# A change to a kernel

A Trainium2 kernel in Tile for eight cores. Each change is traced through the code before it is run; then its result is given, and at the end why.

## The reference

~~~python
import numpy as np
import jax
import jax.numpy as jnp
def _softmax(x, axis=-1):
    return jax.nn.softmax(x, axis=axis)
def _gelu(x):
    return jax.nn.gelu(x, approximate=True)
def _silu(x):
    return jax.nn.silu(x)
def _sigmoid(x):
    return jax.nn.sigmoid(x)
def _layernorm(x, axis=-1, eps=1e-05):
    m = jnp.mean(x, axis=axis, keepdims=True)
    v = jnp.var(x, axis=axis, keepdims=True)
    return (x - m) / jnp.sqrt(v + eps)
def _scatter_add(tgt, idx, src, axis=0):
    return tgt.at[idx].add(src)
def _segment_sum(src, seg, n):
    return jax.ops.segment_sum(src, seg, n)
kernel_name = 'mk_adaln_d1_jaxref_r8_ed8d82'
def setup_float32(seed: int=0):
    np.random.seed(seed)
    _w = jnp.asarray
    def _L0_attn_setup():
        import math
        import jax, jax.numpy as jnp
        import numpy as np
        B, T, E, H = (2, 256, 256, 16)
        D = E // H
        def _alibi_slopes(n):
            start = 2.0 ** (-2.0 ** (-(math.log2(n) - 3)))
            return np.array([start * start ** i for i in range(n)], dtype=np.float32)
        key = jax.random.key(0)
        ks = jax.random.split(key, 5)
        w_scale = 0.02
        return {'x': jax.random.normal(ks[0], (B, T, E), dtype=jnp.float32), 'Wq': jax.random.normal(ks[1], (E, E), dtype=jnp.float32) * w_scale, 'bq': jnp.zeros((E,), jnp.float32), 'Wk': jax.random.normal(ks[2], (E, E), dtype=jnp.float32) * w_scale, 'bk': jnp.zeros((E,), jnp.float32), 'Wv': jax.random.normal(ks[3], (E, E), dtype=jnp.float32) * w_scale, 'bv': jnp.zeros((E,), jnp.float32), 'Wo': jax.random.normal(ks[4], (E, E), dtype=jnp.float32) * w_scale, 'bo': jnp.zeros((E,), jnp.float32), 'slopes': jnp.asarray(_alibi_slopes(H))}
    _L0_attn_in = _L0_attn_setup()
    def _L0_ffn_setup():
        import jax, jax.numpy as jnp
        import numpy as np
        TOP_K = 4
        NUM_EXPERTS = 16
        key = jax.random.key(0)
        ks = jax.random.split(key, 6)
        B, S, H, I, E = (2, 128, 256, 224, NUM_EXPERTS)
        return {'x': jax.random.normal(ks[0], (B, S, H), dtype=jnp.float32), 'router_w': jax.random.normal(ks[1], (E, H), dtype=jnp.float32) * 0.02, 'expert_bias': jnp.zeros((E,), dtype=jnp.float32), 'gate_proj': jax.random.normal(ks[2], (E, H, I), dtype=jnp.float32) * 0.02, 'up_proj': jax.random.normal(ks[3], (E, H, I), dtype=jnp.float32) * 0.02, 'down_proj': jax.random.normal(ks[4], (E, I, H), dtype=jnp.float32) * 0.02}
    _L0_ffn_in = _L0_ffn_setup()
    _L0_c = _w((lambda *s: np.random.randn(*s).astype(np.float32) * 0.05)(1, 256))
    _L0_wmod = _w((lambda *s: np.random.randn(*s).astype(np.float32) * 0.05)(256, 6 * 256) * 256 ** (-0.5))
    _d = {'L0_attn_x': _L0_attn_in['x'], 'L0_attn_Wq': _L0_attn_in['Wq'], 'L0_attn_bq': _L0_attn_in['bq'], 'L0_attn_Wk': _L0_attn_in['Wk'], 'L0_attn_bk': _L0_attn_in['bk'], 'L0_attn_Wv': _L0_attn_in['Wv'], 'L0_attn_bv': _L0_attn_in['bv'], 'L0_attn_Wo': _L0_attn_in['Wo'], 'L0_attn_bo': _L0_attn_in['bo'], 'L0_attn_slopes': _L0_attn_in['slopes'], 'L0_ffn_router_w': _L0_ffn_in['router_w'], 'L0_ffn_expert_bias': _L0_ffn_in['expert_bias'], 'L0_ffn_gate_proj': _L0_ffn_in['gate_proj'], 'L0_ffn_up_proj': _L0_ffn_in['up_proj'], 'L0_ffn_down_proj': _L0_ffn_in['down_proj'], 'L0_c': _L0_c, 'L0_wmod': _L0_wmod}
    _x0 = _d['L0_attn_x']
    _d['L0_attn_x'] = jax.random.normal(jax.random.fold_in(jax.random.key(0), 1), (1, 1024, 256), dtype=_x0.dtype)
    del _x0
    return _d
def reference_float32(L0_attn_x, L0_attn_Wq, L0_attn_bq, L0_attn_Wk, L0_attn_bk, L0_attn_Wv, L0_attn_bv, L0_attn_Wo, L0_attn_bo, L0_attn_slopes, L0_ffn_router_w, L0_ffn_expert_bias, L0_ffn_gate_proj, L0_ffn_up_proj, L0_ffn_down_proj, L0_c, L0_wmod):
    def _L0_attn_ref(x, Wq, bq, Wk, bk, Wv, bv, Wo, bo, slopes):
        import math
        import jax, jax.numpy as jnp
        import numpy as np
        B, T, E, H = (2, 256, 256, 16)
        D = E // H
        def _alibi_slopes(n):
            start = 2.0 ** (-2.0 ** (-(math.log2(n) - 3)))
            return np.array([start * start ** i for i in range(n)], dtype=np.float32)
        b, t, e = x.shape
        h, d = (H, e // H)
        scaling = d ** (-0.5)
        q = (jnp.einsum('bte,fe->btf', x, Wq) + bq) * scaling
        k = jnp.einsum('bte,fe->btf', x, Wk) + bk
        v = jnp.einsum('bte,fe->btf', x, Wv) + bv
        q = q.reshape(b, t, h, d)
        k = k.reshape(b, t, h, d)
        v = v.reshape(b, t, h, d)
        scores = jnp.einsum('bihd,bjhd->bhij', q, k)
        pos = jnp.arange(t)
        alibi = -jnp.abs(pos[None, :] - pos[:, None]).astype(scores.dtype)
        scores = scores + slopes[:, None, None] * alibi
        probs = jax.nn.softmax(scores.astype(jnp.float32), axis=-1).astype(scores.dtype)
        out = jnp.einsum('bhij,bjhd->bihd', probs, v).reshape(b, t, e)
        return jnp.einsum('bte,fe->btf', out, Wo) + bo
    def _L0_ffn_ref(x, router_w, expert_bias, gate_proj, up_proj, down_proj):
        import jax, jax.numpy as jnp
        import numpy as np
        TOP_K = 4
        NUM_EXPERTS = 16
        logits = jnp.einsum('bsh,eh->bse', x, router_w) + expert_bias
        scores = jax.nn.softmax(logits, axis=-1)
        top_w, top_idx = jax.lax.top_k(scores, TOP_K)
        top_w = top_w / jnp.sum(top_w, axis=-1, keepdims=True)
        g = jnp.einsum('bsh,khe->bske', x, gate_proj)
        u = jnp.einsum('bsh,khe->bske', x, up_proj)
        act = jax.nn.silu(g) * u
        out = jnp.einsum('bske,keh->bskh', act, down_proj)
        sel = jnp.take_along_axis(out, top_idx[..., None], axis=2)
        return jnp.sum(sel * top_w[..., None], axis=2)
    x = L0_attn_x
    mod = (_silu(L0_c) @ L0_wmod).reshape(L0_c.shape[0], 6, 1, -1)
    sa, ca, ga, sb, cb, gb = (mod[:, 0], mod[:, 1], mod[:, 2], mod[:, 3], mod[:, 4], mod[:, 5])
    ga = (2 * (ga >= 0) - 1) * jnp.maximum(jnp.abs(ga), 0.25)
    gb = (2 * (gb >= 0) - 1) * jnp.maximum(jnp.abs(gb), 0.25)
    h = _layernorm(x, axis=-1) * (1 + ca) + sa
    x = x + ga * _L0_attn_ref(h, L0_attn_Wq, L0_attn_bq, L0_attn_Wk, L0_attn_bk, L0_attn_Wv, L0_attn_bv, L0_attn_Wo, L0_attn_bo, L0_attn_slopes)
    h = _layernorm(x, axis=-1) * (1 + cb) + sb
    x = x + gb * _L0_ffn_ref(h, L0_ffn_router_w, L0_ffn_expert_bias, L0_ffn_gate_proj, L0_ffn_up_proj, L0_ffn_down_proj)
    return x
_drawn_inputs = setup_float32
def setup_float32(seed=0):
    import zlib
    import numpy as np
    out = dict(_drawn_inputs(seed))
    spreads = {'L0_attn_bq': (0.0, 0.8),
     'L0_attn_bk': (0.0, 0.8),
     'L0_attn_bv': (0.0, 0.8),
     'L0_attn_bo': (0.0, 0.331),
     'L0_ffn_expert_bias': (0.0, 0.8)}
    factors = {'L0_attn_Wq': 8.0,
     'L0_attn_Wk': 8.0,
     'L0_attn_Wv': 8.0,
     'L0_attn_Wo': 6.051,
     'L0_attn_slopes': 8.0,
     'L0_ffn_router_w': 8.0,
     'L0_ffn_gate_proj': 8.0,
     'L0_ffn_up_proj': 8.0,
     'L0_ffn_down_proj': 8.0}
    for name, (base, spread) in spreads.items():
        noise = np.random.default_rng([zlib.crc32(name.encode()), seed]).standard_normal(out[name].shape)
        drawn = base * np.exp(spread * noise) if base else spread * noise
        out[name] = jnp.asarray(drawn.astype(out[name].dtype))
    for name, factor in factors.items():
        out[name] = (out[name] * factor).astype(out[name].dtype)
    return out
def setup_inputs():
    return {k: jnp.asarray(v).astype(jnp.bfloat16) for k, v in setup_float32(0).items()}
def reference(**inputs):
    out = reference_float32(**{k: v.astype(jnp.float32) for k, v in inputs.items()})
    return jax.tree.map(lambda v: v.astype(jnp.bfloat16), out)
~~~

## The kernel

This version passes the check below.

~~~python
import contextlib
import numpy as np
import concourse.bass as bass
from concourse import mybir
from concourse.replica_groups import get_cc_xor_peer_info
BF = mybir.dt.bfloat16
F32 = mybir.dt.float32
HF = mybir.dt.float16
ACT = mybir.ActivationFunctionType
ALU = mybir.AluOpType
SHIFT = 48.0
def input_shard_spec():
    return {}
def _tables():
    p = np.arange(128)
    ident = np.eye(128, dtype=np.float32)
    negabs = -np.abs(p[:, None] - p[None, :]).astype(np.float32)
    d = p % 32
    mq = np.zeros((128, 128), np.float32)
    mq[d < 16] = 1.0
    mq[d == 16] = -4.0 * np.arange(128)
    mq[(d == 17) | (d == 18)] = 4.0
    mq[d == 19] = -4.0 * SHIFT
    gm = np.zeros((128, 128), np.float32)
    cs = np.zeros((128, 4), np.float32)
    for h in range(16):
        gm[h, (h % 4) * 32:(h % 4) * 32 + 32] = 1.0
        cs[h, h // 4] = 1.0
    cst = np.concatenate([ident, gm, cs, negabs, mq], axis=1).astype(np.float16)
    mk = np.zeros((8, 128, 8, 128), np.float32)
    lo = np.arange(128, dtype=np.float32)
    for pid in range(8):
        for k in range(8):
            jb = (pid + k) % 8
            s = float(np.sign(pid - jb))
            mk[pid, d < 16, k, :] = 1.0
            mk[pid, d == 16, k, :] = s
            mk[pid, d == 17, k, :] = s * (jb - pid) * 128.0
            mk[pid, d == 18, k, :] = s * lo
            mk[pid, d == 19, k, :] = 1.0
    return cst, mk.reshape(8 * 128, 1024).astype(np.float16)
def kernel(tc, ins, outs):
    nc = tc.nc
    out = outs[0]
    V, S, G, T = nc.vector, nc.scalar, nc.gpsimd, nc.tensor
    x = ins["L0_attn_x"]
    cst_np, mk_np = _tables()
    cst_d = nc.inline_tensor(cst_np, name="cst_tab")
    mk_d = nc.inline_tensor(mk_np, name="mk_tab")
    es = contextlib.ExitStack()
    sb = es.enter_context(tc.sbuf_pool(name="sb", bufs=1))
    pp = es.enter_context(tc.psum_pool(name="pp", bufs=1))
    Sb = [pp.tile([128, 2, 512], F32, name=f"S{i}") for i in range(2)]
    Ob = pp.tile([128, 512], F32, name="O")
    Pj = [pp.tile([128, 512], F32, name=f"J{i}") for i in range(2)]
    Tb = pp.tile([128, 512], F32, name="Tr")
    rot = {"j": 0, "s": 0, "p": 0}
    def nxt(key, lst):
        rot[key] += 1
        return lst[rot[key] % len(lst)]
    def trv(dt):
        return Tb[:].bitcast(dt)
    def st(shape, dt, name):
        return sb.tile(shape, dt, name=name)
    xt = [st([128, 256], BF, f"xt{k}") for k in range(8)]
    ccol = st([128, 2], BF, "ccol")
    wm = st([128, 2, 1536], BF, "wm")
    cst = st([128, 516], HF, "cst")
    mk = st([128, 1024], HF, "mk")
    wqn = st([128, 2, 256], BF, "wqn")
    wkn = st([128, 2, 256], BF, "wkn")
    wvn = st([128, 2, 256], BF, "wvn")
    won = st([128, 2, 256], BF, "won")
    gk = st([16, 2, 32], BF, "gk")
    slbc = st([128, 16], BF, "slbc")
    ebbc = st([128, 16], BF, "ebbc")
    bvc = st([128, 2], BF, "bvc")
    boc = st([128, 2], BF, "boc")
    rwn = st([16, 256], BF, "rwn")
    wgu = st([128, 16, 2, 2, 224], BF, "wgu")
    wdn = st([128, 28, 256], BF, "wdn")
    junk = st([128, 512], HF, "junk")
    es.enter_context(tc.manual_schedule(engines={mybir.EngineType.PE, mybir.EngineType.Activation,
                                                 mybir.EngineType.DVE, mybir.EngineType.SP,
                                                 mybir.EngineType.Pool}))
    S.preload_act_table_set("natural_log_exp_and_others")
    V.memset(gk[:], 0.0)
    V.memset(gk[:, 0, 17:20], 1.0)
    V.memset(gk[:, 1, 16:20], 1.0)
    V.memset(junk[:], 0.0)
    WkT = st([128, 2, 16, 32], BF, "WkT")
    WqT = st([128, 2, 16, 32], BF, "WqT")
    QBD = st([128, 4, 4, 128], HF, "QBD")
    Va = st([128, 8, 16, 17], HF, "Va")
    eps = st([128, 1], F32, "eps")
    V.memset(eps[:], 1e-5)
    V.memset(WkT[:], 0.0)
    V.memset(WqT[:], 0.0)
    V.memset(QBD[:], 0.0)
    V.memset(Va[:, :, :, 16:17], 1.0)
    nc.sync.dma_start(out=ccol[:], in_=ins["L0_c"][0, :].rearrange("(p k) -> p k", k=2))
    wm_d = ins["L0_wmod"][:, :].rearrange("(p k) f -> p k f", k=2)
    def wn(ap):
        return ap.rearrange("(m p) e -> p m e", p=128)
    nc.scalar.dma_start(out=cst[:], in_=cst_d[:, :])
    nc.scalar.dma_start(out=wkn[:], in_=wn(ins["L0_attn_Wk"][:, :]))
    nc.scalar.dma_start(out=wm[:, :, 0:512], in_=wm_d[:, :, 0:512])
    pid_s = nc.sync.partition_id()
    def ldx(k):
        off = ((pid_s + k) % 8) * 128
        nc.sync.dma_start(out=xt[k][:], in_=x[0, bass.ds(off, 128), :])
    ldx(0)
    ldx(1)
    nc.scalar.dma_start(out=wqn[:], in_=wn(ins["L0_attn_Wq"][:, :]))
    nc.scalar.dma_start(out=wvn[:], in_=wn(ins["L0_attn_Wv"][:, :]))
    nc.sync.dma_start(out=mk[:], in_=mk_d[bass.ds(pid_s * 128, 128), :])
    for k in range(2, 4):
        ldx(k)
    for k in range(4, 8):
        ldx(k)
    nc.sync.dma_start(out=wm[:, :, 512:1536], in_=wm_d[:, :, 512:1536])
    nc.sync.dma_start(out=won[:], in_=wn(ins["L0_attn_Wo"][:, :]))
    nc.sync.dma_start(out=rwn[:], in_=ins["L0_ffn_router_w"][:, :])
    with nc.allow_non_contiguous_dma("small bias vectors"):
        sl = ins["L0_attn_slopes"][:]
        G.dma_start(out=gk[:, 0, 16:17], in_=sl.rearrange("(h o) -> h o", o=1))
        G.dma_start(out=gk[:, 0, 0:16], in_=ins["L0_attn_bk"][:].rearrange("(h d) -> h d", d=16))
        G.dma_start(out=gk[:, 1, 0:16], in_=ins["L0_attn_bq"][:].rearrange("(h d) -> h d", d=16))
        G.dma_start(out=slbc[:], in_=sl.partition_broadcast(128))
    gp, up, dp = ins["L0_ffn_gate_proj"], ins["L0_ffn_up_proj"], ins["L0_ffn_down_proj"]
    dpf = dp[:, :, :].rearrange("e i h -> (e i) h").rearrange("(c p) h -> p c h", p=128)
    for g in range(4):
        es4 = slice(4 * g, 4 * g + 4)
        nc.sync.dma_start(out=wgu[:, es4, 0], in_=gp[es4].rearrange("e (p k) i -> p e k i", k=2))
        nc.sync.dma_start(out=wgu[:, es4, 1], in_=up[es4].rearrange("e (p k) i -> p e k i", k=2))
        nc.sync.dma_start(out=wdn[:, 7 * g:7 * g + 7], in_=dpf[:, 7 * g:7 * g + 7])
    ident = cst[:, 0:128]
    gmk = cst[0:16, 128:256]
    csl = cst[0:16, 256:260]
    negabs = cst[:, 260:388]
    mq = cst[:, 388:516]
    def warm(n, cols=512):
        for _ in range(n):
            T.matmul(Sb[0][:, 0, 0:cols], lhsT=junk[:, 0:128], rhs=junk[:, 0:cols], start=True, stop=True)
    identb_t = st([128, 128], BF, "identb")
    mv = st([128, 8, 2], F32, "mv")
    rstd = st([128, 8], F32, "rstd")
    xh = [st([128, 2, 256], HF, f"xh{c}") for c in range(4)]
    hT = [st([128, 2, 256], HF, f"hT{c}") for c in range(4)]
    KT = [st([128, 4, 256], HF, f"KT{c}") for c in range(4)]
    Mq4 = st([128, 4, 128], HF, "Mq4")
    bst = [st([128, 6], F32, f"bst{i}") for i in range(4)]
    def ln_stats(k):
        V.bn_stats(out=bst[k % 4][:], in_=xt[k][:])
        V.bn_aggr(out=mv[:, k], in_=bst[k % 4][:])
    def ln_rstd(a, b):
        S.activation(out=rstd[:, a:b], in_=mv[:, a:b, 1], func=ACT.Ln, bias=eps[:])
        S.activation(out=rstd[:, a:b], in_=rstd[:, a:b], func=ACT.Exp, scale=-0.5)
    def ln_norm(k, eng=None):
        (eng or V).tensor_scalar(out=xh[k // 2][:, k % 2], in0=xt[k][:], scalar1=mv[:, k, 0:1],
                        scalar2=rstd[:, k:k + 1], op0=ALU.subtract, op1=ALU.mult)
    ce = st([128, 2], F32, "ce")
    sc = st([128, 2], F32, "sc")
    shl = st([128, 2, 2], BF, "shl")
    mod = st([128, 12], F32, "mod")
    mhl = st([128, 12, 2], F32, "mhl")
    wmv = wm[:].rearrange("p k (s u) -> p k s u", u=256)
    def modpart(lo, hi):
        mp = nxt("j", Pj)[:, 0:24].rearrange("p (a b) -> p a b", b=2)
        for ch in range(lo, hi):
            s, h = ch // 2, ch % 2
            for k in range(2):
                if s in (3, 4):
                    lw = wmv[:, k, s].rearrange("p (q two) -> p two q", two=2)[:, h]
                else:
                    lw = wmv[:, k, s, h * 128:(h + 1) * 128]
                T.matmul(mp[:, ch, :], lhsT=lw, rhs=shl[:, k, :], start=(ch == lo and k == 0),
                         stop=(ch == hi - 1 and k == 1), skip_group_check=True)
        V.tensor_copy(out=mhl[:, lo:hi], in_=mp[:, lo:hi])
        V.tensor_tensor(out=mod[:, lo:hi], in0=mhl[:, lo:hi, 0], in1=mhl[:, lo:hi, 1], op=ALU.add)
    def wtrans(src, dt=BF):
        ps = trv(dt)[:, 0:512].rearrange("p (k m f) -> p k m f", k=2, m=2)
        for kk in range(2):
            for m in range(2):
                T.transpose(ps[:, kk, m, :], src[:, m, kk * 128:(kk + 1) * 128],
                            identb_t[:] if dt == BF else ident)
        return ps
    def padview(ps):
        return ps.rearrange("p k m (h d) -> p k (m h) d", d=16)
    gl = st([16, 2, 4, 32], HF, "gl")
    acol = st([128, 2, 4], F32, "acol")
    def fr_trans(c, split=False):
        ps = trv(HF)[:, 0:512].rearrange("p (k t) -> p k t", k=2)
        for kk in range(2):
            for b in range(2):
                T.transpose(ps[:, kk, b * 128:(b + 1) * 128], xh[c][:, b, kk * 128:(kk + 1) * 128], ident)
        for kk in range(2):
            if split and kk == 1:
                S.activation(out=hT[c][:, kk], in_=ps[:, kk], func=ACT.Identity, bias=mod[:, kk:kk + 1],
                             scale=mod[:, 2 + kk:3 + kk])
            else:
                V.tensor_scalar(out=hT[c][:, kk], in0=ps[:, kk], scalar1=mod[:, 2 + kk:3 + kk],
                                scalar2=mod[:, kk:kk + 1], op0=ALU.mult, op1=ALU.add)
    WkTf = WkT[:].rearrange("p k h d -> p k (h d)")
    WqTf = WqT[:].rearrange("p k h d -> p k (h d)")
    WvT = st([128, 2, 256], BF, "WvT")
    def fr_k_mm(c, half):
        ps = nxt("j", Pj)[:].rearrange("p (a t) -> p a t", a=2)
        for c2 in range(2):
            cc = 2 * half + c2
            for kk in range(2):
                T.matmul(ps[:, c2], lhsT=WkTf[:, kk, cc * 128:(cc + 1) * 128], rhs=hT[c][:, kk],
                         start=(kk == 0), stop=(kk == 1))
        return ps
    def fr_k_ev(c, half, ps):
        for c2 in range(2):
            cc = 2 * half + c2
            V.scalar_tensor_tensor(out=KT[c][:, cc], in0=mk[:, c * 256:(c + 1) * 256],
                                   scalar=acol[:, 0, cc:cc + 1], in1=ps[:, c2], op0=ALU.mult, op1=ALU.add)
    def fr_k(c, half):
        fr_k_ev(c, half, fr_k_mm(c, half))
    qps = Ob[:].rearrange("p (a t) -> p a t", a=4)
    def fr_q_mm(half):
        for cc in range(2 * half, 2 * half + 2):
            T.matmul(qps[:, cc], lhsT=ident, rhs=Mq4[:, cc], start=True, stop=False)
            for kk in range(2):
                T.matmul(qps[:, cc], lhsT=WqTf[:, kk, cc * 128:(cc + 1) * 128], rhs=hT[0][:, kk, 0:128],
                         start=False, stop=(kk == 1))
    def fr_q_ev(half, r, eng):
        h2_ = slice(2 * half, 2 * half + 2)
        rs = slice(32 * r, 32 * r + 32)
        if eng is V:
            V.tensor_scalar(out=QBD[rs, h2_, r], in0=qps[rs, h2_], scalar1=0.25, scalar2=None, op0=ALU.mult)
        else:
            S.activation(out=QBD[rs, h2_, r], in_=qps[rs, h2_], func=ACT.Copy, scale=0.25)
    def fr_v(c):
        ps = nxt("j", Pj)[:].rearrange("p (a t) -> p a t", a=2)
        for b in range(2):
            for kk in range(2):
                T.matmul(ps[:, b], lhsT=hT[c][:, kk, b * 128:(b + 1) * 128], rhs=WvT[:, kk],
                         start=(kk == 0), stop=(kk == 1))
        S.activation(out=Va[:, 2 * c:2 * c + 2, :, 0:16], in_=ps.rearrange("p b (h d) -> p b h d", d=16),
                     func=ACT.Copy)
    slI = st([128, 4, 4, 128], HF, "slI")
    slv = slbc[:].rearrange("p (c r) -> p c r", r=4)
    for c in range(4):
        G.tensor_tensor(out=slI[:, c], in0=ident.unsqueeze(1).broadcast_to([128, 4, 128]),
                        in1=slv[:, c].unsqueeze(2).broadcast_to([128, 4, 128]), op=ALU.mult)
    with nc.allow_non_contiguous_dma("small bias vectors"):
        G.dma_start(out=bvc[:], in_=ins["L0_attn_bv"][:].rearrange("(k p) -> p k", p=128))
        G.dma_start(out=boc[:], in_=ins["L0_attn_bo"][:].rearrange("(k p) -> p k", p=128))
        G.dma_start(out=ebbc[:], in_=ins["L0_ffn_expert_bias"][:].partition_broadcast(128))
    land = st([128, 8, 256], BF, "land")
    warm(5)
    S.activation(out=ce[:], in_=ccol[:], func=ACT.Exp, scale=-1.0)
    V.tensor_copy(out=identb_t[:], in_=ident)
    V.tensor_scalar(out=ce[:], in0=ce[:], scalar1=1.0, scalar2=None, op0=ALU.add)
    V.reciprocal(out=ce[:], in_=ce[:])
    V.tensor_tensor(out=sc[:], in0=ce[:], in1=ccol[:], op=ALU.mult)
    V.tensor_copy(out=shl[:, :, 0], in_=sc[:])
    V.tensor_tensor(out=shl[:, :, 1], in0=sc[:], in1=shl[:, :, 0], op=ALU.subtract)
    psk = wtrans(wkn)
    S.activation(out=WkT[:, :, :, 0:16], in_=padview(psk), func=ACT.Copy)
    V.tensor_copy(out=gk[:, 1, 17:19], in_=gk[:, 0, 16:17].broadcast_to([16, 2]))
    for q in range(2):
        V.tensor_tensor(out=gl[:, q], in0=gk[:, q].unsqueeze(1).broadcast_to([16, 4, 32]),
                        in1=gmk.rearrange("p (r d) -> p r d", d=32), op=ALU.mult)
    ln_stats(0)
    ln_stats(1)
    ln_rstd(0, 2)
    warm(3)
    aps = nxt("j", Pj)[:, 0:8].rearrange("p (q c) -> p q c", q=2)
    for q in range(2):
        T.matmul(aps[:, q], lhsT=gl[:, q].rearrange("p r d -> p (r d)"), rhs=csl, start=(q == 0),
                 stop=(q == 1), skip_group_check=True)
    V.tensor_copy(out=acol[:], in_=aps)
    modpart(0, 4)
    V.tensor_scalar(out=mod[:, 2:4], in0=mod[:, 2:4], scalar1=1.0, scalar2=None, op0=ALU.add)
    psq = wtrans(wqn)
    S.activation(out=WqT[:, :, :, 0:16], in_=padview(psq), func=ACT.Copy)
    ln_norm(0)
    ln_norm(1)
    for cc in range(4):
        V.tensor_scalar(out=Mq4[:, cc], in0=mq, scalar1=acol[:, 1, cc:cc + 1], scalar2=None, op0=ALU.mult)
    warm(1)
    psv = wtrans(wvn)
    S.activation(out=WvT[:].rearrange("p k f -> p (k f)"), in_=psv.rearrange("p k m f -> p (k m f)"),
                 func=ACT.Copy)
    warm(2)
    fr_trans(0, True)
    ln_stats(2)
    ln_stats(3)
    ln_rstd(2, 4)
    warm(1)
    fr_q_mm(0)
    kp0 = fr_k_mm(0, 0)
    fr_q_mm(1)
    kp1 = fr_k_mm(0, 1)
    for r in range(4):
        fr_q_ev(0, r, S)
    fr_k_ev(0, 0, kp0)
    fr_q_ev(1, 0, V)
    fr_q_ev(1, 1, V)
    fr_k_ev(0, 1, kp1)
    ln_norm(2)
    ln_norm(3)
    def qrest():
        fr_q_ev(1, 2, S)
        fr_q_ev(1, 3, S)
    def ln47():
        for k in range(4, 8):
            ln_stats(k)
    def ln47b():
        ln_rstd(4, 8)
        for k in range(4, 8):
            ln_norm(k, G)
        G.memset(land[:], 0.0)
    Pt = [st([128, 2, 4, 128], BF, f"P{i}") for i in range(4)]
    ops_ = Ob[:, 0:272].rearrange("p (h d) -> p h d", d=17)
    def s_mm(b, hh):
        ps = nxt("s", Sb)
        c, off = b // 2, (b % 2) * 128
        for c2 in range(2):
            cc = 2 * hh + c2
            if b == 0:
                T.matmul(ps[:, c2], lhsT=negabs, rhs=slI[:, cc], start=True, stop=False)
            T.matmul(ps[:, c2], lhsT=KT[c][:, cc, off:off + 128], rhs=QBD[:, cc], start=(b != 0), stop=True)
        P = nxt("p", Pt)
        S.activation(out=P[:].rearrange("p a r q -> p a (r q)"), in_=ps[:], func=ACT.Exp)
        return P
    def pv_mm(b, hh, P, first, last):
        for c2 in range(2):
            for r in range(4):
                h = 4 * (2 * hh + c2) + r
                T.matmul(ops_[:, h], lhsT=P[:, c2, r], rhs=Va[:, b, h],
                         start=first and c2 == 0 and r == 0, stop=last and c2 == 1 and r == 3,
                         skip_group_check=True)
    def attention(order, work):
        slots = [(b, hh) for b in order for hh in range(2)]
        pend = []
        n = 0
        for i, (b, hh) in enumerate(slots):
            P = s_mm(b, hh)
            pend.append((b, hh, P))
            if work:
                f = work.pop(0)
                if f is not None:
                    f()
            if len(pend) > 1:
                pv_mm(*pend.pop(0), first=n == 0, last=False)
                n += 1
        while pend:
            pv_mm(*pend.pop(0), first=n == 0, last=True)
    sg = st([128, 2, 2], F32, "sg")
    ga = st([128, 2, 2], F32, "ga")
    wos = st([128, 2, 256], HF, "wos")
    WoT = st([128, 2, 256], HF, "WoT")
    gab = st([128, 2, 2], BF, "gab")
    xres = st([128, 256], F32, "xres")
    gbb = st([128, 256], F32, "gbb")
    rwT = st([128, 2, 16], BF, "rwT")
    def prep1():
        modpart(4, 12)
        V.tensor_scalar(out=mod[:, 8:10], in0=mod[:, 8:10], scalar1=1.0, scalar2=None, op0=ALU.add)
        gv = mod[:].rearrange("p (a s k) -> p a s k", a=2, s=3)[:, :, 2]
        V.tensor_scalar(out=sg[:], in0=gv, scalar1=0.0, scalar2=2.0, op0=ALU.is_ge, op1=ALU.mult)
        V.tensor_scalar(out=sg[:], in0=sg[:], scalar1=-1.0, scalar2=None, op0=ALU.add)
        V.tensor_tensor(out=ga[:], in0=gv, in1=sg[:], op=ALU.mult)
        V.scalar_tensor_tensor(out=ga[:], in0=ga[:], scalar=0.25, in1=sg[:], op0=ALU.max, op1=ALU.mult)
        for m in range(2):
            V.tensor_scalar(out=wos[:, m], in0=won[:, m], scalar1=ga[:, 0, m:m + 1], scalar2=None,
                            op0=ALU.mult)
        V.tensor_tensor(out=gab[:, 0], in0=ga[:, 0], in1=boc[:], op=ALU.mult)
        V.tensor_copy(out=gab[:, 1], in_=ga[:, 1])
    def prep2():
        ps = wtrans(wos, HF)
        V.tensor_copy(out=WoT[:].rearrange("p k f -> p (k f)"), in_=ps.rearrange("p k m f -> p (k m f)"))
    def prep3():
        bps = nxt("j", Pj)[:].rearrange("p (q m f) -> p q m f", q=2, m=2)
        for q in range(2):
            for m in range(2):
                T.matmul(bps[:, q, m], lhsT=gab[:, q, m:m + 1].broadcast_to([128, 128]), rhs=ident,
                         start=True, stop=True)
        V.tensor_tensor(out=xres[:], in0=bps[:, 0].rearrange("p m f -> p (m f)"), in1=xt[0][:], op=ALU.add)
        V.tensor_copy(out=gbb[:], in_=bps[:, 1].rearrange("p m f -> p (m f)"))
        rps = trv(BF)[:, 0:32].rearrange("p (k e) -> p k e", k=2)
        rwv = rwn[:].rearrange("e (p k) -> e k p", k=2)
        for k in range(2):
            T.transpose(rps[:, k], rwv[:, k], identb_t[0:16, 0:16])
        V.tensor_copy(out=rwT[:], in_=rps)
    work = [lambda: (qrest(), fr_v(0)), lambda: fr_trans(1, True), lambda: (fr_k(1, 0), ln47()),
            lambda: (fr_k(1, 1), ln47b()), lambda: fr_v(1)]
    for c in range(2, 4):
        work += [lambda c=c: fr_trans(c, True), lambda c=c: fr_k(c, 0), lambda c=c: fr_k(c, 1),
                 lambda c=c: fr_v(c)]
    work += [prep1, prep2, prep3]
    attention([1, 0, 2, 3, 4, 5, 6, 7], work)
    rz = st([128, 16], F32, "rz")
    an = st([128, 16, 16], HF, "an")
    aT = st([128, 2, 128], HF, "aT")
    x2 = st([128, 256], F32, "x2")
    bs2 = st([128, 6], F32, "bs2")
    mv2 = st([128, 2], F32, "mv2")
    rs2 = st([128, 1], F32, "rs2")
    x2h = st([128, 256], HF, "x2h")
    h2 = st([128, 2, 128], HF, "h2")
    lg = st([128, 16], F32, "lg")
    t8 = st([128, 8], F32, "t8")
    nb = st([128, 1], F32, "nb")
    zr = st([128, 16], F32, "zr")
    th = st([128, 16], F32, "th")
    dn = st([128, 16], F32, "dn")
    ex = st([128, 16], F32, "ex")
    wt = st([128, 16], F32, "wt")
    sm = st([128, 1], F32, "sm")
    def chain():
        V.reciprocal(out=rz[:], in_=ops_[:, :, 16])
        V.tensor_tensor(out=an[:], in0=ops_[:, :, 0:16], in1=rz[:].unsqueeze(2).broadcast_to([128, 16, 16]),
                        op=ALU.mult)
        anf = an[:].rearrange("p h d -> p (h d)")
        tps = trv(HF)[:, 0:256].rearrange("p (k t) -> p k t", k=2)
        for kk in range(2):
            T.transpose(tps[:, kk], anf[:, kk * 128:(kk + 1) * 128], ident)
        V.tensor_tensor(out=aT[:], in0=tps, in1=bvc[:].unsqueeze(2).broadcast_to([128, 2, 128]), op=ALU.add)
        xps = nxt("j", Pj)[:, 0:256]
        for kk in range(2):
            T.matmul(xps, lhsT=aT[:, kk], rhs=WoT[:, kk], start=(kk == 0), stop=(kk == 1))
        V.tensor_tensor(out=x2[:], in0=xps, in1=xres[:], op=ALU.add)
        V.bn_stats(out=bs2[:], in_=x2[:])
        V.bn_aggr(out=mv2[:], in_=bs2[:])
        S.activation(out=rs2[:], in_=mv2[:, 1:2], func=ACT.Ln, bias=eps[:])
        S.activation(out=rs2[:], in_=rs2[:], func=ACT.Exp, scale=-0.5)
        S.preload_act_table(ACT.Silu)
        V.tensor_scalar(out=x2h[:], in0=x2[:], scalar1=mv2[:, 0:1], scalar2=rs2[:], op0=ALU.subtract,
                        op1=ALU.mult)
        hps = trv(HF)[:, 0:256].rearrange("p (k t) -> p k t", k=2)
        x2v = x2h[:].rearrange("p (q k) -> p k q", k=2)
        for k in range(2):
            T.transpose(hps[:, k], x2v[:, k], ident)
        for k in range(2):
            V.tensor_scalar(out=h2[:, k], in0=hps[:, k], scalar1=mod[:, 8 + k:9 + k],
                            scalar2=mod[:, 6 + k:7 + k], op0=ALU.mult, op1=ALU.add)
    def router():
        lps = nxt("j", Pj)[:, 0:16]
        for k in range(2):
            T.matmul(lps, lhsT=h2[:, k], rhs=rwT[:, k], start=(k == 0), stop=(k == 1))
        V.tensor_tensor(out=lg[:], in0=lps, in1=ebbc[:], op=ALU.add)
        V.max(out=t8[:], in_=lg[:])
        V.tensor_scalar(out=nb[:], in0=t8[:, 0:1], scalar1=-0.5, scalar2=None, op0=ALU.mult)
        V.memset(t8[:, 4:8], 3.0e38)
        S.activation(out=th[:], in_=lg[:], func=ACT.Tanh, bias=nb[:], scale=0.5)
        V.match_replace(out=zr[:], in_to_replace=t8[:], in_values=lg[:], imm_value=-3.0e38)
        V.tensor_scalar(out=dn[:], in0=th[:], scalar1=-1.0, scalar2=1.0, op0=ALU.mult, op1=ALU.add)
        V.reciprocal(out=dn[:], in_=dn[:])
        V.scalar_tensor_tensor(out=ex[:], in0=th[:], scalar=1.0, in1=dn[:], op0=ALU.add, op1=ALU.mult)
        V.scalar_tensor_tensor(out=wt[:], in0=zr[:], scalar=-3.0e38, in1=ex[:], op0=ALU.is_equal,
                               op1=ALU.mult, accum_out=sm[:])
        V.reciprocal(out=sm[:], in_=sm[:])
        V.tensor_scalar(out=wt[:], in0=wt[:], scalar1=sm[:], scalar2=None, op0=ALU.mult)
    act = st([128, 16 * 224], BF, "act")
    actT = st([128, 28, 128], BF, "actT")
    silb = [st([128, 2, 224], BF, f"sil{i}") for i in range(2)]
    fps = Ob[:, 0:256]
    def gu_mm(pr):
        ps = nxt("s", Sb)
        for e2 in range(2):
            for k in range(2):
                T.matmul(ps[:, e2, 0:448], lhsT=h2[:, k], rhs=wgu[:, 2 * pr + e2, :, k, :],
                         start=(k == 0), stop=(k == 1))
        return ps
    def gu_act(pr, ps):
        sl_ = silb[pr % 2]
        S.activation(out=sl_[:], in_=ps[:, :, 0:224], func=ACT.Silu)
        for e2 in range(2):
            e = 2 * pr + e2
            V.scalar_tensor_tensor(out=act[:, e * 224:(e + 1) * 224], in0=ps[:, e2, 224:448],
                                   scalar=wt[:, e:e + 1], in1=sl_[:, e2], op0=ALU.mult, op1=ALU.mult)
    def gu(pr):
        gu_act(pr, gu_mm(pr))
    def tr(g, half):
        c0, n = (7 * g, 4) if half == 0 else (7 * g + 4, 3)
        bank = Tb if half == 0 else nxt("j", Pj)
        ps = bank[:].bitcast(BF)[:, 0:512].rearrange("p (a t) -> p a t", a=4)
        for j in range(n):
            T.transpose(ps[:, j], act[:, (c0 + j) * 128:(c0 + j + 1) * 128], identb_t[:])
        if half == 0:
            S.activation(out=actT[:, c0:c0 + n], in_=ps[:, 0:n], func=ACT.Copy)
        else:
            V.tensor_copy(out=actT[:, c0:c0 + n], in_=ps[:, 0:n])
    def down(g):
        for j in range(7):
            ch = 7 * g + j
            T.matmul(fps, lhsT=actT[:, ch], rhs=wdn[:, ch], start=(ch == 0), stop=(ch == 27))
    def ffn():
        p0 = gu_mm(0)
        router()
        p1 = gu_mm(1)
        gu_act(0, p0)
        gu_act(1, p1)
        for g in range(4):
            if g < 3:
                gu(2 * g + 2)
            tr(g, 0)
            if g < 3:
                gu(2 * g + 3)
            tr(g, 1)
            if g > 0:
                down(g - 1)
        down(3)
    chain()
    ffn()
    y = st([128, 256], F32, "y")
    yb = st([128, 256], BF, "yb")
    V.tensor_tensor(out=y[:], in0=fps, in1=gbb[:], op=ALU.mult)
    V.tensor_tensor(out=yb[:], in0=y[:], in1=x2[:], op=ALU.add)
    with tc.collective(replica_groups=[list(range(8))], shared_outs=[land[:]], sems=1) as cc:
        for arm in tc.SwitchCoreId([mybir.EngineType.Pool], n=128):
            rank = arm.logical % 8
            base = arm.logical - rank
            if rank == 0:
                tot = 0
                for r in range(1, 8):
                    info = get_cc_xor_peer_info(base + r, r, node_id_4=arm.node_id_4)
                    tot += bin(info.peer_dma_mask).count("1")
                cc.wait_entry_barrier(synchronizes=[land[:]])
                cc.wait_inc(cc.sems[0], tot, acquire=[land[:]])
            else:
                info = get_cc_xor_peer_info(base + rank, rank, node_id_4=arm.node_id_4)
                cc.remote_dma(land[:, rank, :], yb[:], remote_sem=cc.sems[0], pid=info.peer_pid,
                              routing_id=info.peer_routing_id, dma_engine_mask=info.peer_dma_mask)
    nc.sync.dma_start(out=out[0, 0:128, :], in_=yb[:])
    nc.scalar.dma_start(out=out[0, 128:1024, :].rearrange("(r p) f -> p r f", p=128), in_=land[:, 1:8, :])
    es.close()
~~~

## The check

Each version is built for the chip and then run in the instruction-level simulator with its race detector on. The run must end, and the outputs must be finite and agree with the reference within bounds. A version can fail by a data race, a semaphore race, a deadlock, NaN or inf, wrong values, a read of memory that it has not written, or a refusal by the build. The simulator fills memory that was never written with NaN and refuses most reads of bytes that still belong to an earlier tile. Tile gives a tile its slot at its first write; tiles of one tag take their slots in the order in which the code first writes them, while other ready work may be reordered; a deadlock over slots is found when the kernel is built.

## Change 1, to the kernel above

~~~diff
--- before.py
+++ after.py
@@ -98,13 +98,11 @@
     V.memset(WqT[:], 0.0)
     V.memset(QBD[:], 0.0)
     V.memset(Va[:, :, :, 16:17], 1.0)
-    nc.sync.dma_start(out=ccol[:], in_=ins["L0_c"][0, :].rearrange("(p k) -> p k", k=2))
     wm_d = ins["L0_wmod"][:, :].rearrange("(p k) f -> p k f", k=2)
     def wn(ap):
         return ap.rearrange("(m p) e -> p m e", p=128)
     nc.scalar.dma_start(out=cst[:], in_=cst_d[:, :])
     nc.scalar.dma_start(out=wkn[:], in_=wn(ins["L0_attn_Wk"][:, :]))
-    nc.scalar.dma_start(out=wm[:, :, 0:512], in_=wm_d[:, :, 0:512])
     pid_s = nc.sync.partition_id()
     def ldx(k):
         off = ((pid_s + k) % 8) * 128
@@ -112,6 +110,7 @@
     ldx(0)
     ldx(1)
     nc.scalar.dma_start(out=wqn[:], in_=wn(ins["L0_attn_Wq"][:, :]))
+    nc.scalar.dma_start(out=wm[:, :, 0:512], in_=wm_d[:, :, 0:512])
     nc.scalar.dma_start(out=wvn[:], in_=wn(ins["L0_attn_Wv"][:, :]))
     nc.sync.dma_start(out=mk[:], in_=mk_d[bass.ds(pid_s * 128, 128), :])
     for k in range(2, 4):
@@ -123,6 +122,7 @@
     nc.sync.dma_start(out=rwn[:], in_=ins["L0_ffn_router_w"][:, :])
     with nc.allow_non_contiguous_dma("small bias vectors"):
         sl = ins["L0_attn_slopes"][:]
+        G.dma_start(out=ccol[:], in_=ins["L0_c"][0, :].rearrange("(p k) -> p k", k=2))
         G.dma_start(out=gk[:, 0, 16:17], in_=sl.rearrange("(h o) -> h o", o=1))
         G.dma_start(out=gk[:, 0, 0:16], in_=ins["L0_attn_bk"][:].rearrange("(h d) -> h d", d=16))
         G.dma_start(out=gk[:, 1, 0:16], in_=ins["L0_attn_bq"][:].rearrange("(h d) -> h d", d=16))
@@ -139,9 +139,9 @@
     csl = cst[0:16, 256:260]
     negabs = cst[:, 260:388]
     mq = cst[:, 388:516]
-    def warm(n, cols=512):
+    def warm(n, cols=512, bank=None):
         for _ in range(n):
-            T.matmul(Sb[0][:, 0, 0:cols], lhsT=junk[:, 0:128], rhs=junk[:, 0:cols], start=True, stop=True)
+            T.matmul((Sb[0][:, 0] if bank is None else bank)[:, 0:cols], lhsT=junk[:, 0:128], rhs=junk[:, 0:cols], start=True, stop=True)
     identb_t = st([128, 128], BF, "identb")
     mv = st([128, 8, 2], F32, "mv")
     rstd = st([128, 8], F32, "rstd")
@@ -178,8 +178,8 @@
                          stop=(ch == hi - 1 and k == 1), skip_group_check=True)
         V.tensor_copy(out=mhl[:, lo:hi], in_=mp[:, lo:hi])
         V.tensor_tensor(out=mod[:, lo:hi], in0=mhl[:, lo:hi, 0], in1=mhl[:, lo:hi, 1], op=ALU.add)
-    def wtrans(src, dt=BF):
-        ps = trv(dt)[:, 0:512].rearrange("p (k m f) -> p k m f", k=2, m=2)
+    def wtrans(src, dt=BF, bank=None):
+        ps = (Tb[:] if bank is None else bank).bitcast(dt)[:, 0:512].rearrange("p (k m f) -> p k m f", k=2, m=2)
         for kk in range(2):
             for m in range(2):
                 T.transpose(ps[:, kk, m, :], src[:, m, kk * 128:(kk + 1) * 128],
@@ -252,68 +252,67 @@
         G.dma_start(out=ebbc[:], in_=ins["L0_ffn_expert_bias"][:].partition_broadcast(128))
     land = st([128, 8, 256], BF, "land")
     warm(5)
+    V.tensor_copy(out=identb_t[:], in_=ident)
     S.activation(out=ce[:], in_=ccol[:], func=ACT.Exp, scale=-1.0)
-    V.tensor_copy(out=identb_t[:], in_=ident)
+    psk = wtrans(wkn)
+    S.activation(out=WkT[:, :, :, 0:16], in_=padview(psk), func=ACT.Copy)
     V.tensor_scalar(out=ce[:], in0=ce[:], scalar1=1.0, scalar2=None, op0=ALU.add)
     V.reciprocal(out=ce[:], in_=ce[:])
     V.tensor_tensor(out=sc[:], in0=ce[:], in1=ccol[:], op=ALU.mult)
     V.tensor_copy(out=shl[:, :, 0], in_=sc[:])
     V.tensor_tensor(out=shl[:, :, 1], in0=sc[:], in1=shl[:, :, 0], op=ALU.subtract)
-    psk = wtrans(wkn)
-    S.activation(out=WkT[:, :, :, 0:16], in_=padview(psk), func=ACT.Copy)
+    ln_stats(0)
+    ln_stats(1)
+    ln_rstd(0, 2)
     V.tensor_copy(out=gk[:, 1, 17:19], in_=gk[:, 0, 16:17].broadcast_to([16, 2]))
     for q in range(2):
         V.tensor_tensor(out=gl[:, q], in0=gk[:, q].unsqueeze(1).broadcast_to([16, 4, 32]),
                         in1=gmk.rearrange("p (r d) -> p r d", d=32), op=ALU.mult)
-    ln_stats(0)
-    ln_stats(1)
-    ln_rstd(0, 2)
-    warm(3)
+    warm(2)
+    psq = wtrans(wqn, bank=Sb[1][:, 0])
+    S.activation(out=WqT[:, :, :, 0:16], in_=padview(psq), func=ACT.Copy)
     aps = nxt("j", Pj)[:, 0:8].rearrange("p (q c) -> p q c", q=2)
     for q in range(2):
         T.matmul(aps[:, q], lhsT=gl[:, q].rearrange("p r d -> p (r d)"), rhs=csl, start=(q == 0),
                  stop=(q == 1), skip_group_check=True)
     V.tensor_copy(out=acol[:], in_=aps)
+    ln_norm(0)
+    ln_norm(1)
+    warm(2)
     modpart(0, 4)
     V.tensor_scalar(out=mod[:, 2:4], in0=mod[:, 2:4], scalar1=1.0, scalar2=None, op0=ALU.add)
-    psq = wtrans(wqn)
-    S.activation(out=WqT[:, :, :, 0:16], in_=padview(psq), func=ACT.Copy)
-    ln_norm(0)
-    ln_norm(1)
+    fr_trans(0, True)
+    psv = wtrans(wvn, bank=Sb[1][:, 1])
     for cc in range(4):
         V.tensor_scalar(out=Mq4[:, cc], in0=mq, scalar1=acol[:, 1, cc:cc + 1], scalar2=None, op0=ALU.mult)
-    warm(1)
-    psv = wtrans(wvn)
-    S.activation(out=WvT[:].rearrange("p k f -> p (k f)"), in_=psv.rearrange("p k m f -> p (k m f)"),
-                 func=ACT.Copy)
-    warm(2)
-    fr_trans(0, True)
-    ln_stats(2)
-    ln_stats(3)
-    ln_rstd(2, 4)
     warm(1)
     fr_q_mm(0)
     kp0 = fr_k_mm(0, 0)
     fr_q_mm(1)
     kp1 = fr_k_mm(0, 1)
+    ln_stats(2)
     for r in range(4):
         fr_q_ev(0, r, S)
     fr_k_ev(0, 0, kp0)
+    ln_stats(3)
+    ln_rstd(2, 4)
     fr_q_ev(1, 0, V)
     fr_q_ev(1, 1, V)
     fr_k_ev(0, 1, kp1)
     ln_norm(2)
     ln_norm(3)
+    for k in range(4, 8):
+        ln_stats(k)
     def qrest():
         fr_q_ev(1, 2, S)
         fr_q_ev(1, 3, S)
-    def ln47():
-        for k in range(4, 8):
-            ln_stats(k)
+        S.activation(out=WvT[:].rearrange("p k f -> p (k f)"), in_=psv.rearrange("p k m f -> p (k m f)"),
+                     func=ACT.Copy)
     def ln47b():
         ln_rstd(4, 8)
+    def ln47c():
         for k in range(4, 8):
-            ln_norm(k, G)
+            ln_norm(k)
         G.memset(land[:], 0.0)
     Pt = [st([128, 2, 4, 128], BF, f"P{i}") for i in range(4)]
     ops_ = Ob[:, 0:272].rearrange("p (h d) -> p h d", d=17)
@@ -388,8 +387,8 @@
         for k in range(2):
             T.transpose(rps[:, k], rwv[:, k], identb_t[0:16, 0:16])
         V.tensor_copy(out=rwT[:], in_=rps)
-    work = [lambda: (qrest(), fr_v(0)), lambda: fr_trans(1, True), lambda: (fr_k(1, 0), ln47()),
-            lambda: (fr_k(1, 1), ln47b()), lambda: fr_v(1)]
+    work = [lambda: (qrest(), fr_v(0)), lambda: (fr_trans(1, True), ln47b()), lambda: fr_k(1, 0),
+            lambda: (fr_k(1, 1), ln47c()), lambda: fr_v(1)]
     for c in range(2, 4):
         work += [lambda c=c: fr_trans(c, True), lambda c=c: fr_k(c, 0), lambda c=c: fr_k(c, 1),
                  lambda c=c: fr_v(c)]
@@ -418,10 +417,12 @@
         V.tensor_tensor(out=an[:], in0=ops_[:, :, 0:16], in1=rz[:].unsqueeze(2).broadcast_to([128, 16, 16]),
                         op=ALU.mult)
         anf = an[:].rearrange("p h d -> p (h d)")
+        warm(3)
         tps = trv(HF)[:, 0:256].rearrange("p (k t) -> p k t", k=2)
         for kk in range(2):
             T.transpose(tps[:, kk], anf[:, kk * 128:(kk + 1) * 128], ident)
         V.tensor_tensor(out=aT[:], in0=tps, in1=bvc[:].unsqueeze(2).broadcast_to([128, 2, 128]), op=ALU.add)
+        warm(2)
         xps = nxt("j", Pj)[:, 0:256]
         for kk in range(2):
             T.matmul(xps, lhsT=aT[:, kk], rhs=WoT[:, kk], start=(kk == 0), stop=(kk == 1))
@@ -433,6 +434,7 @@
         S.preload_act_table(ACT.Silu)
         V.tensor_scalar(out=x2h[:], in0=x2[:], scalar1=mv2[:, 0:1], scalar2=rs2[:], op0=ALU.subtract,
                         op1=ALU.mult)
+        warm(9)
         hps = trv(HF)[:, 0:256].rearrange("p (k t) -> p k t", k=2)
         x2v = x2h[:].rearrange("p (q k) -> p k q", k=2)
         for k in range(2):
@@ -441,6 +443,7 @@
             V.tensor_scalar(out=h2[:, k], in0=hps[:, k], scalar1=mod[:, 8 + k:9 + k],
                             scalar2=mod[:, 6 + k:7 + k], op0=ALU.mult, op1=ALU.add)
     def router():
+        warm(1)
         lps = nxt("j", Pj)[:, 0:16]
         for k in range(2):
             T.matmul(lps, lhsT=h2[:, k], rhs=rwT[:, k], start=(k == 0), stop=(k == 1))
@@ -492,8 +495,8 @@
             ch = 7 * g + j
             T.matmul(fps, lhsT=actT[:, ch], rhs=wdn[:, ch], start=(ch == 0), stop=(ch == 27))
     def ffn():
+        router()
         p0 = gu_mm(0)
-        router()
         p1 = gu_mm(1)
         gu_act(0, p0)
         gu_act(1, p1)
~~~

### Trace

1. The diff, in its order.
- The `ccol` load moves from SP to the Pool queue. `wm[:, :, 0:512]` stays on the Activation queue but now follows `wqn`.
- `warm` gains `bank`, with default `Sb[0][:, 0]`. `wtrans` gains `bank`, with default `Tb`.
- Prologue: `psk` moves ahead of the `ce` arithmetic, and `ln_stats(0/1)` and `ln_rstd(0, 2)` move up. `psq` goes to `Sb[1][:, 0]` and `psv` to `Sb[1][:, 1]`. `ln_norm(0/1)` precedes `modpart(0, 4)`. `fr_trans(0, True)` precedes `psv` and `Mq4`. `ln_stats(2)` to `ln_stats(7)` spread out.
- `qrest` gains the `WvT` copy out of `psv`. `ln47` goes away. `ln47b` keeps `ln_rstd(4, 8)`; `ln47c` takes the norms on V and the `land` memset on G.
- The work list is regrouped.
- `chain` gains `warm(3)`, `warm(2)` and `warm(9)`; `router` gains `warm(1)`; `ffn` calls `router` before `gu_mm(0)`.

2. Loads. `ccol` is written by `G.dma_start(out=ccol[:], ...)` before its first reader, `S.activation(out=ce[:], in_=ccol[:], ...)`. Same bytes and name, and Tile supplies the wait. `wm[:, :, 0:512]` is read by `modpart(0, 4)`, which covers s = 0 and 1, columns 0 to 511. Its DMA is written earlier in the code. Both close.

3. Could the new engine orders form a cycle? The engines are under `manual_schedule`, so each queue follows the written order.
- ACT: Exp of `ce`, `WkT` copy, Ln/Exp for `rstd`, `WqT` copy.
- V: `identb_t`, the `ce` chain, stats, `gl`, `acol`.
- PE: `warm(5)`, `wtrans(wkn)`, `warm(2)`, `wtrans(wqn)`, `aps`.

Each awaited producer stands earlier in the one program text, so no cycle forms. The tiles are one per name, so no slot is reused either.

4. PSUM layout: `Sb` is 2 × 4 KiB, four banks; `Ob`, two `Pj` and `Tb` make eight. `Sb[1][:, 0]` is one 2 KiB bank and `Sb[1][:, 1]` the next. `bitcast(BF)[:, 0:512]` is 1024 bytes per partition, that is fp32 columns 0 to 255 of the bank. The transposes write runs of 128 bf16 at unit step, even and word-aligned. The Trainium skill's PSUM page says each element then lands at its own address. Legal.

5. `psq` lifetime: it is written by `wtrans(wqn, bank=Sb[1][:, 0])` and copied to `WqT` in the next line. Nothing touches `Sb[1]` between; `warm(2)` writes `Sb[0][:, 0]`. `fr_q_mm` reads `WqTf` later. Closed.

6. `psv` lifetime: is its bank untouched until the copy? The writer is `psv = wtrans(wvn, bank=Sb[1][:, 1])`. The reader is now inside `qrest`:
`S.activation(out=WvT[:]..., in_=psv..., func=ACT.Copy)`.
`qrest` runs only as the first element of `work[0]`. Between them come `warm(1)` (bank `Sb[0][:, 0]`), `fr_q_mm` (`Ob`), `fr_k_mm` (`Pj`) and V and ACT work. Then comes `attention`, which must be run by hand.

7. `attention([1, 0, 2, ...], work)`, i = 0, (b, hh) = (1, 0). The body begins `P = s_mm(b, hh)`, and only after that `f = work.pop(0)` and `f()`. Inside `s_mm`, `ps = nxt("s", Sb)`. `rot["s"]` starts at 0 and no earlier call uses key "s" (`warm` and `wtrans` index `Sb` directly). The counter becomes 1, and 1 % 2 = 1, so `ps` is `Sb[1]`.

For c2 = 0 and 1:
`T.matmul(ps[:, c2], lhsT=KT[0][:, cc, 128:256], rhs=QBD[:, cc], start=(b != 0), stop=True)`
With b = 1, `start` is True. For c2 = 1 the matmul writes all 512 fp32 columns of `Sb[1][:, 1]`, the bank that still holds `psv`.

8. Does anything read `psv` before that overwrite? `psv` appears only in the `qrest` copy, and `qrest` is called only in the first work lambda, after `s_mm(1, 0)`. The old code copied `WvT` directly after `wtrans(wvn)`; that copy is removed. Both accesses are to one tile, so Tile orders the copy as a read after the score matmul. It is an ordered read of the wrong contents, with no race, and all the bytes are written.

9. What does the copy deliver? It reads fp32 columns 0 to 255 of scores for cc = 1, r = 0 and 1, as 512 bf16 per partition. Each fp32 score gives two bf16 values. The high half is a plausible rounded score; the low half is the bottom 16 mantissa bits, whose bits 14 to 7 act as a bf16 exponent. The scores are fp32 sums of products of fp16 `KT` and `QBD`, over 16 dims plus the alibi rows, so those low bits are generally populated and near random.

There are 128 × 256 = 32768 low halves. About one in 256 has exponent 0xFF, which is about 128 NaN or inf patterns. Many others reach 1e10 to 1e38.

10. Follow it. `fr_v(0)`, in the same lambda, multiplies `hT[0]` by `WvT[:, kk]`. A NaN or inf in a weight column spoils that output column for every token, and huge finite entries spoil others. The result is copied to `Va`, which is fp16, where magnitudes past 65504 do not fit. `fr_v(1)` to `fr_v(3)` reuse the same `WvT`. `pv_mm` spreads it to `ops_`, then `an`, `aT` and `x2`; the residual carries it to `yb` and `out`. The outcome is non-finite rather than merely inaccurate.

11. Remaining places, briefly.
- `ln_stats(4..7)` reuse `bst[k % 4]` in order on V, after `bn_aggr` of the earlier ones. Fine.
- `ln47b` runs in work slot 1, `ln47c` in slot 3, and `fr_trans(2)` in slot 5, so `rstd[4:8]` and `xh[2..3]` are written first. V may read all the SBUF operands of `ln_norm`.
- `land` is zeroed by G long before the collective.

12. `warm` in `chain` writes `Sb[0][:, 0]`. The last attention slot is i = 15, count 16, 16 % 2 = 0, so `Sb[0]` holds the final scores. Their Exp reader precedes `pv_mm`, which precedes the `ops_` read, and Tile orders the overwrite behind the Exp. `router` with its `warm(1)` now runs before `gu_mm(0)`; count 17 gives `Sb[1]` for `p0` and 18 gives `Sb[0]` for `p1`, written after the warm. `wt` is ready before `gu_act`. These close.

13. Weighing. One fault stands, and it holds on every schedule: the first `s_mm` overwrites `psv` in `Sb[1][:, 1]` before `qrest` copies it. The copy is ordered, so a race report is not expected, and the bytes are written, so an unwritten read is not either. Reinterpreting fp32 scores as bf16 weights should produce NaN or inf at `WvT` or the first `fr_v`. Finite wrong values are the lesser alternative. The forecast is non-finite values.

Verdict before the run: it produces NaN or inf (chance of passing: 2 in 100).

### Result

The version produced NaN or inf.

~~~text
concourse.bass_interp.WorkerFailure: Worker process crashed during simulation: 1 (exit code 1), 2 (exit code 1), 3 (exit code 1), 4 (exit code 1), 5 (exit code 1), 6 (exit code 1), 7 (exit code 1), 8 (exit code 1)
Worker 1 raised bass_rust.NonfiniteError: S1_101 has 118 nan elements, 0.1800537109375%
(The other workers' errors are in this exception's `raised`, and on stderr.)
~~~

## Why change 1 failed

Another version passed the same check. Against the failing version:

~~~diff
--- before.py
+++ after.py
@@ -283,6 +283,8 @@
     V.tensor_scalar(out=mod[:, 2:4], in0=mod[:, 2:4], scalar1=1.0, scalar2=None, op0=ALU.add)
     fr_trans(0, True)
     psv = wtrans(wvn, bank=Sb[1][:, 1])
+    S.activation(out=WvT[:].rearrange("p k f -> p (k f)"), in_=psv.rearrange("p k m f -> p (k m f)"),
+                 func=ACT.Copy)
     for cc in range(4):
         V.tensor_scalar(out=Mq4[:, cc], in0=mq, scalar1=acol[:, 1, cc:cc + 1], scalar2=None, op0=ALU.mult)
     warm(1)
@@ -306,8 +308,6 @@
     def qrest():
         fr_q_ev(1, 2, S)
         fr_q_ev(1, 3, S)
-        S.activation(out=WvT[:].rearrange("p k f -> p (k f)"), in_=psv.rearrange("p k m f -> p (k m f)"),
-                     func=ACT.Copy)
     def ln47b():
         ln_rstd(4, 8)
     def ln47c():
~~~

The failing version moves the only reader of `psv` past the point where its bank is reused. `psv = wtrans(wvn, bank=Sb[1][:, 1])` leaves the transposed Wv as bf16 in fp32 columns 0 to 255 of that bank. The copy into `WvT` stands in `qrest`, the first work item.

`attention` calls `s_mm(b, hh)` before `work.pop(0)`. The first `nxt("s", Sb)` makes the counter 1 and picks `Sb[1]`; slot (1, 0) has `start=True`, so its c2 = 1 matmul overwrites all 512 columns of the bank. The copy then reads fp32 scores as bf16.

The message fits that read: 118 elements at 0.1800537109375% make a total of 65536, which is 128 × 512, the size of the bf16 view. The message names S1_101 without the instruction. In the code only the `psq` and `psv` copies read a bf16 view of that size from `Sb[1]`, and the `psq` copy stands before any score is written, so the reader with score bits under it is the `psv` copy.

The rule comes from the code: copy a bank out before the rotation hands it on. The first hunk puts the copy directly after `wtrans`, and the second removes the late one. This cures it; the passing kernel had the copy there too, with `psv` in `Tb`. On a chip, not run, the same ordered overwrite stands, so `WvT` would be built from score bits and the result harmed; this is more than a checker objection.

The trace in hindsight. Step 7 decided it, by finding `s_mm` ahead of `f()` and the first rotation landing on `Sb[1]`; step 8 closed it.

Step 13 has the right copy but is one access late on the place: "at `WvT` or the first `fr_v`". The message reports S1_101, the PSUM source of the `WvT` copy, before any `fr_v` product.

Step 9's estimate of "about 128 NaN or inf patterns" out of 32768 low halves recounts correctly; the message has 118 NaN among 65536 elements, both halves counted. Its view of the low mantissa bits as near random was a guess, and the count supports it. The result settles the doubt between non-finite and merely wrong values.

To carry over. When an evacuation from a borrowed PSUM bank is moved into a deferred work item, run the rotation by hand to the first call, and check that the work item comes before the matmul that takes the bank back.
